# A change to a kernel

A Trainium2 kernel in raw Bass. Each change is traced through the code before it is run; then its result is given, and at the end why.

## The inputs

From the reference program:

~~~python
kernel_name = 'mk_seq_preln_d1_jaxref_r8_1a4e0c'
~~~

The reference program's inputs, by name, type and shape:

~~~text
L0_attn_x: float32 [1, 2048, 128]
L0_attn_W_spin: float32 [128, 128]
L0_attn_b_spin: float32 [128]
L0_attn_W_global: float32 [128, 128]
L0_attn_W_J: float32 [128, 128]
L0_attn_beta: float32 [1]
L0_ffn_w_ln1: float32 [128]
L0_ffn_Wq: float32 [128, 1024]
L0_ffn_Wkva: float32 [128, 48]
L0_ffn_Wkvb: float32 [16, 512]
L0_ffn_Wo: float32 [1024, 128]
L0_ffn_w_ln2: float32 [128]
L0_ffn_Wgate: float32 [128, 8]
L0_ffn_expert_bias: float32 [8]
L0_ffn_Wg: float32 [8, 128, 64]
L0_ffn_Wu: float32 [8, 128, 64]
L0_ffn_Wd: float32 [8, 64, 128]
L0_ffn_sWg: float32 [1, 128, 64]
L0_ffn_sWu: float32 [1, 128, 64]
L0_ffn_sWd: float32 [1, 64, 128]
~~~

## The kernel

This version passes the check below. Parts that the changes do not touch are left out, as marked.

~~~python
from contextlib import ExitStack
import concourse.bass as bass
from concourse import mybir
from concourse.alu_op_type import AluOpType as ALU
F32 = mybir.dt.float32
F32R = mybir.dt.float32r
U32 = mybir.dt.uint32
ACT = mybir.ActivationFunctionType
AX = mybir.AxisListType
P = 128
N = 2048
NB = N // P
GB = 4
NG = NB // GB
BANK = 512
H = 16
HG = 4
LAT = 16
ROPE = 32
NOPE = 32
KD = LAT + ROPE
VW = 32
EXPERT_BLOCKS = ((0, 4), (4, 4), (8, 4), (12, 3), (15, 1))
E = 8
EI = 64
EPS = 1e-5
BIG = 1e30
SCALE_A = 1.0 / float(P) ** 0.5
SCALE_B = 0.125
SLOTS = 16
AV_LAG = 3
Y_LAG = 2
PREP = 50
X_LAG = 8
ROW_LAG = 2
NM_LEAD = 6
ST_BANKS = (0, 1)
MX_BANKS = (2, 4, 5)
SB, MB = len(ST_BANKS), len(MX_BANKS)
def key_blocks(i):
    return [i] + list(range(i))
EARLY = 8
EMPTIES = {"lt": "dve", "xr": "act", "qp": "act", "tq": "act", "tk": "act", "nm": "act", "yt": "dve", "yn": "act", "yo": "dve",
           "hx": "act", "lg": "dve", "eg": "gate", "eu": "dve", "ec": "dve", "ed": "dve"}
def plan_layers():
    def project(i):
        return [("xr", i), ("qp", i, 0), ("qp", i, 1)]
    def stack(i):
        return [("tk", i)] + [("tq", i, g) for g in range(4)]
    def maxima(i):
        return [("mx", i, h, c) for h in range(H) for c in range(i // 4 + 1)]
    def experts(t):
        steps = [("hx", t), ("lg", t), ("eg", t, 0), ("lx", t), ("eu", t, 0), ("ra", t), ("rb", t), ("rt", t), ("eg", t, 1), ("eu", t, 1)]
        steps += [("eg", t, 2), ("eu", t, 2), ("ec", t, 0), ("eg", t, 3), ("eu", t, 3), ("ec", t, 1), ("eg", t, 4), ("eu", t, 4)]
        return steps + [("ec", t, 2), ("ec", t, 3), ("ed", t)]
    early = {}
    for n, steps in ((10, project(0)), (11, project(1) + stack(0)), (12, project(2) + stack(1)), (13, project(3) + stack(2))):
        for m, step in enumerate(steps):
            early[n, m] = step
    first, second = maxima(0), maxima(1)
    plan = []
    for n in range(NB // 2):
        plan += [("lf", n)] + first[2 * n:2 * n + 2]
    plan.append(("nr", 0))
    for n in range(NB // 2):
        plan += [("lf", NB // 2 + n)] + second[2 * n:2 * n + 2]
        if n == 1:
            plan.append(("nm", 0))
    plan += [("nr", 1), ("st", 0, 0, 0), ("nm", 1)]
    late = []
    slot = 0
    side = []
    for i in range(NB):
        tiles = [(g, j) for j in key_blocks(i) for g in range(4)]
        count = len(tiles)
        y_lag = min(Y_LAG, i + 1)
        by = max(1, count - NM_LEAD, count * 6 // 10)
        maxi = maxima(i + 1) if 1 <= i < NB - 1 else []
        if i < 2:
            maxi = maxima(2)[:H // 2] if i == 0 else maxima(2)[H // 2:]
        prep = (stack(i + 2) if 1 <= i < NB - 2 else []) + (project(i + 3) if 1 <= i < NB - 3 else [])
        prep_by = max(1, count * PREP // 100)
        starts = [first for first, _ in EXPERT_BLOCKS]
        if i in starts[1:]:
            t, start = starts.index(i) - 1, slot + AV_LAG + 4 * Y_LAG + X_LAG
            end = slot + 4 * sum(range(i + 1, i + 1 + EXPERT_BLOCKS[t + 1][1])) - 4
            steps = experts(t)
            side = [(start + (end - start) * n // len(steps), step) for n, step in enumerate(steps)]
        for n, (g, j) in enumerate(tiles):
            if slot > 0:
                plan.append(("st", i, g, j))
            if g == 3:
                wait = AV_LAG + (4 if j == i and i > 0 else 0)
                late.append((slot + wait, len(late), ("av", i, j)))
            if n == count - 1:
                for m, kind in enumerate(("yt", "yn", "yo")):
                    late.append((slot + AV_LAG + (m + 1) * y_lag, 99, (kind, i)))
            plan += [x[2] for x in sorted(late) if x[0] <= slot]
            late = [x for x in late if x[0] > slot]
            plan += maxi[min(n, by) * len(maxi) // by:min(n + 1, by) * len(maxi) // by]
            if n + 1 == by and maxi and i > 0:
                plan.append(("nr", i + 1))
            if n + 1 == min(by + ROW_LAG, count) and maxi and i > 0:
                plan.append(("nm", i + 1))
            plan += prep[min(n, prep_by) * len(prep) // prep_by:min(n + 1, prep_by) * len(prep) // prep_by]
            plan += [step for at, step in side if at == slot]
            if i == 0 and n == 1:
                plan += [("lt",), ("lh",)]
            if i == 8 and n == 24:
                plan.append(("ln",))
            if i == 8 and n == 31:
                plan.append(("ly",))
            slot += 1
    plan += [x[2] for x in sorted(late)] + experts(len(EXPERT_BLOCKS) - 1)
    spaced, gate, turns = [], None, 0
    for step in plan:
        turns += step[0] in EMPTIES
        if gate and (turns == 2 or step == ("eu",) + gate):
            spaced.append(("gc",) + gate)
            gate = None
        spaced.append(step)
        if gate and step[0] == "st":
            spaced.append(("gc",) + gate)
            gate = None
        if step[0] == "eg":
            gate, turns = step[1:], 0
    return early, spaced
def build(nc, x, w_spin, b_spin, w_global, w_j, beta, w_ln1, w_ln2, w_nope, w_all, w_kv, w_out,
          w_gate, e_bias, w_eg, w_eu, w_ed, w_sd, ident, future, iota, cos, sin, out):
    early, plan = plan_layers()
    turn, emptied, tally = {}, [], {"act": 0, "dve": 0, "gate": 0}
    all_steps = [early[at] for at in sorted(early)] + plan
    max_no, tile_no, av_no = {}, {}, {}
    for step in all_steps:
        if step[0] in EMPTIES:
            who = EMPTIES[step[0]]
            tally[who] += 1
            turn[step] = len(emptied)
            emptied.append((who, tally[who]))
        elif step[0] == "mx":
            max_no[step] = len(max_no)
        elif step[0] == "st":
            tile_no[step[1:]] = len(tile_no)
        elif step[0] == "av":
            av_no[step] = len(av_no)
    av_order = {}
    for _, i, j in av_no:
        av_order.setdefault(i, []).append(j)
    tile_keys = {n: key for key, n in tile_no.items()}
    def av_count(n):
        i, _, j = tile_keys[n]
        return av_no["av", i, j] + 1
    def chunk(i, c):
        k0, k1 = c * BANK, min((c + 1) * BANK, (i + 1) * P)
        return k0, k1, (i * P - k0 if k1 == (i + 1) * P else k1 - k0)
    ctx = ExitStack()
    with ctx:
        def sb(name, shape, dt=F32):
            return ctx.enter_context(nc.sbuf_tensor(name, shape, dt))
        def sem(name):
            return ctx.enter_context(nc.semaphore(name))
        psum = ctx.enter_context(nc.psum_tensor("psum", [P, 8, BANK], F32))
# ... lines 163 to 180 left out
        X = sb("X", [P, NB, P]); X1 = X; Y = sb("Y", [P, NB, P]); YR = sb("YR", [P, NB, P])
# ... lines 182 to 196 left out
        def take(count):
            nonlocal used
            used += count
            return region[:, used - count:used]
# ... lines 201 to 269 left out
        def tokens(t):
            return slice(t * BANK, (t + 1) * BANK)
        def group(t):
            return slice(t * GB, (t + 1) * GB)
        def expert_tokens(t):
            first, count = EXPERT_BLOCKS[t]
            return slice(first * P, (first + count) * P)
        def expert_blocks(t):
            first, count = EXPERT_BLOCKS[t]
            return slice(first, first + count)
        def bank4(b):
            return psum[:, b, :].rearrange("p (a c) -> p a c", a=GB)
        def misc(T):
            return psum[:, 7 if T < len(early) else 6 + (T - len(early)) % 2, :]
        def turn_before(T):
            E0 = len(early)
            return T - 1 if 0 < T < E0 else T - 2 if T >= E0 + 2 else None
        def wait_emptied(eng, T):
            who, count = emptied[T]
            eng.wait_ge({"act": act_emptied, "dve": dve_emptied, "gate": gate_copied}[who], count)
        HALVES = ((0, 1 + H // 2), (1 + H // 2, 1 + H))
        ROUTE_STEPS = 12
        @block.sync
        def _(sp):
            for t in range(NG):
                sp.dma_start(X[:, group(t), :], x_view[:, group(t), :]).then_inc(x_in[t], 16)
                if t == 0:
                    sp.dma_start(idn[:], ident).then_inc(idn_in, 16)
            for dst, src in first_loads:
                sp.dma_start(dst[:], src).then_inc(w_in, 16)
            for dst, src in later_loads:
                sp.dma_start(dst[:], src).then_inc(w2_in, 16)
            for step in plan:
                if step[0] == "nm":
                    i = step[1]
# ... lines 305 to 314 left out
        def _(pe):
            def transpose(dst, src):
                rows = src.shape[0]
                return nc.tensor.transpose(dst, src, idn[0:rows, 0:rows])
# ... lines 319 to 332 left out
            def spins_by_tokens(t):
                pe.wait_ge(s_ready, t + 1)
                if t < 2:
                    pe.wait_ge(xnT_ready, NG)
                else:
                    pe.wait_ge(st_ready, t - 1)
                for u in range(GB):
                    last = transpose(psum[:, 4 + t % 2, u * P:(u + 1) * P], sT[:, (GB * t + u) * P:(GB * t + u + 1) * P])
                last.then_inc(st_filled, 1)
            def absorb():
                pe.wait_ge(w2_in, W2)
                pe.wait_ge(kv_placed, 16)
                for k in range(4):
                    last = nc.tensor.matmul(psum[:, 6, k * 64:(k + 1) * 64], wnope[:, k, :], kv_diag[:, k, :], start=True, stop=True)
                last.then_inc(absorb_filled, 1)
                for k in range(4):
                    c = BANK // 2 + (k // 2) * P
                    last = nc.tensor.matmul(psum[64 * (k % 2):64 * (k % 2) + 64, 6, c:c + P], kv_diag[:, k, :],
                                            wout[:, k, :], start=True, stop=True)
                last.then_inc(absorb_filled, 1)
            def global_field():
                pe.wait_ge(mean_step, 3)
                pe.wait_ge(absorb_ready, 2)
                nc.tensor.matmul(psum[:, 6, 0:P], mean_b[:], wgl[:], start=True, stop=True).then_inc(gi_filled, 1)
            def energy(t):
                pe.wait_ge(s_ready, NG)
                if t >= 1:
                    pe.wait_ge(e_ready, t)
                nc.tensor.matmul(psum[:, 7, :], wj[:], sT[:, tokens(t)], start=True, stop=True).then_inc(e_filled, 1)
            def probs_transposed(n, k):
                pe.wait_ge(exp_done, 2 * n + 1 + k // 2)
                if 4 * n + k >= 2:
                    pe.wait_ge(pT_ready, 4 * n + k - 1)
                for m in range(4):
                    last = transpose(psum[:, 4 + k % 2, m * P:(m + 1) * P], prob[:, n % 2, (4 * k + m) * P:(4 * k + m + 1) * P])
                last.then_inc(pT_filled, 1)
            def local_field(t, m0, m1):
                pe.wait_ge(pT_ready, 16 * (t + 1))
                if t == 0 and m0 == 0:
                    pe.wait_ge(gi_ready, 1)
                if 1 <= t < NG - 1 and m0 == 0:
                    pe.wait_ge(z_ready, GB * t)
                for m in range(m0, m1):
                    last = nc.tensor.matmul(psum[:, 6 if t < NG - 1 else 3, :], s_tok[:, m, :], probT[:, t % 2, m, :],
                                            start=(m == 0), stop=(m == NB - 1))
                if m1 == NB:
                    last.then_inc(o_filled, 1)
            def local_field_by_tokens(t, dst):
                pe.wait_ge(oT_ready, t + 1)
                for u in range(GB):
                    last = transpose(dst[:, u * P:(u + 1) * P], oT[:, u * P:(u + 1) * P])
                last.then_inc(ot_filled if t < NG - 1 else filled, 1)
            def follow(step):
                kind, i = step[0], step[1] if len(step) > 1 else None
                T = turn.get(step)
                if T is not None and turn_before(T) is not None:
                    wait_emptied(pe, turn_before(T))
                if kind == "lf":
# ... lines 391 to 425 left out
                elif kind == "st":
                    _, _, g, j = step
                    n = tile_no[i, g, j]
                    if g == 0 and j == i:
                        pe.wait_ge(max_row_in, 16 * (i + 1))
                    if n >= SB:
# ... lines 432 to 437 left out
                elif kind == "av":
                    j = step[2]
                    first, final = j == av_order[i][0], j == av_order[i][-1]
                    if first:
                        pe.wait_ge(acc_emptied, i) if i >= 1 else pe.wait_ge(oT_ready, NG)
                    pe.wait_ge(tile_exp, tile_no[i, 3, j] + 1)
                    if j == i:
# ... lines 445 to 476 left out
                elif kind in ("eg", "eu"):
                    k, width = step[2], EXPERT_BLOCKS[i][1] * P
                    rows, es = (P, slice(2 * k, 2 * k + 2)) if k < 4 else (EI, slice(E, E + 1))
                    nc.tensor.matmul(misc(T)[0:rows, 0:width], (weg if kind == "eg" else weu)[:, es, :], xfT[:, expert_tokens(i)],
                                     start=True, stop=True).then_inc(filled, 1)
                elif kind == "ec":
# ... lines 483 to 487 left out
                elif kind == "ed":
                    wait_emptied(pe, turn["ec", i, 3])
                    pe.wait_ge(sd_half, 2)
                    for u in range(EXPERT_BLOCKS[i][1]):
                        for k in range(5):
                            rows = P if k < 4 else EI
                            last = nc.tensor.matmul(misc(T)[:, u * P:(u + 1) * P], hT[0:rows, k, u * P:(u + 1) * P],
                                                    wed[:, k, :] if k < 4 else wsd[:], start=(k == 0), stop=(k == 4))
                    last.then_inc(filled, 1)
            energy(0)
            spins_by_tokens(0)
            spins_by_tokens(1)
            for t in range(NG):
                for u in range(GB):
                    n = GB * t + u
                    pe.wait_ge(e_ready, t + 1)
                    for half in range(2):
                        if n >= 1:
                            pe.wait_ge(exp_done, 2 * n - 1 + half)
                        for c in (2 * half, 2 * half + 1):
                            last = nc.tensor.matmul(psum[:, c, :], eT[:, t % 2, u * P:(u + 1) * P], sT[:, tokens(c)], start=True, stop=True)
                        last.then_inc(sc_filled, 1)
                    if n == 0:
                        spins_by_tokens(2)
                        spins_by_tokens(3)
                        absorb()
                        pe.wait_ge(st_ready, NG)
                        pe.wait_ge(idr_ready, 1)
                    if n == 1:
                        global_field()
                    if u == 1 and t < NG - 1:
                        energy(t + 1)
                    if t >= 2 and u == 0:
                        local_field_by_tokens(t - 2, psum[:, 6, :])
                    for m in range(EARLY):
                        if m < 4 and n >= 1:
                            probs_transposed(n - 1, m)
                        if m >= 4 and t >= 1:
                            local_field(t - 1, 4 * u + m - 4, 4 * u + m - 3)
                        if (n, m) in early:
                            pe.wait_ge(e_ready, NG)
                            follow(early[n, m])
            for k in range(4):
                probs_transposed(NB - 1, k)
                if k == 1:
                    local_field_by_tokens(NG - 2, psum[:, 6, :])
            pe.wait_ge(exp_done, 2 * NB)
            pe.wait_ge(pT_ready, 4 * NB)
            pe.wait_ge(oT_ready, NG - 1)
            pe.wait_ge(z_ready, GB * (NG - 1))
            pe.wait_ge(const_set, 3)
            pe.wait_ge(k_one_set, 1)
            for step in plan:
                follow(step)
        @block.scalar
        def _(act):
            act.wait_ge(w_in, W1)
            for t in range(NG):
                act.wait_ge(xnT_filled, t + 1)
                nc.scalar.copy(xnT[:, tokens(t)], psum[:, 4 + t % 2, :]).then_inc(xnT_ready, 1)
            for t in range(NG):
                act.wait_ge(s_filled, t + 1)
                nc.scalar.activation(sT[:, tokens(t)], psum[:, 6 + t % 2, :], ACT.Identity, bias=bsp[:],
                                     accum_out=mean_parts[:, t:t + 1]).then_inc(s_ready, 1)
            def absorb():
                act.wait_ge(w2_in, W2)
                act.wait_ge(absorb_filled, 2)
                nc.scalar.copy(wall[:, 1:H + 1, 0:LAT], psum[:, 6, 0:H * LAT].rearrange("p (h r) -> p h r", h=H)).then_inc(absorb_ready, 1)
                nc.scalar.copy(wvo[:], psum[:, 6, BANK // 2:BANK].rearrange("p (k c) -> p k c", k=2)).then_inc(absorb_ready, 1)
            def energy(t):
                act.wait_ge(e_filled, t + 1)
                nc.scalar.mul(eT[:, t % 2, :], psum[:, 7, :], SCALE_A).then_inc(e_ready, 1)
            def probs_transposed(n, k):
                t, u = n // GB, n % GB
                if u == 0 and k == 0 and t >= 2:
                    act.wait_ge(o_filled, t - 1)
                act.wait_ge(pT_filled, 4 * n + k + 1)
                nc.scalar.copy(probT[:, t % 2, 4 * k:4 * k + 4, u * P:(u + 1) * P], bank4(4 + k % 2)).then_inc(pT_ready, 1)
            def field_tanh(t):
                wait_emptied(act, turn["lt",]) if t == NG - 1 else act.wait_ge(z_ready, GB * (t + 1))
                if t >= 1:
                    act.wait_ge(x1_ready, t)
                nc.scalar.activation(th[:], z[:], ACT.Tanh, scale=bet[:]).then_inc(th_ready, 1)
            def follow(step):
                kind, i = step[0], step[1] if len(step) > 1 else None
                T = turn.get(step)
                if T is not None and emptied[T][0] in ("act", "gate"):
                    act.wait_ge(filled, T + 1)
                if kind == "lh":
                    field_tanh(NG - 1)
                elif kind == "xr":
                    nc.scalar.activation(xrT[:, i % 2, :], misc(T)[:, 0:P], ACT.Copy, scale=ln1[:]).then_inc(act_emptied, 1)
                elif kind == "qp":
                    h0, h1 = HALVES[step[2]]
                    if i >= 1:
                        act.wait_ge(q_high, 4 * (i - 1) + 2 * step[2] + 2)
                    nc.scalar.copy(raw[:, h0:h1, :], misc(T)[:, 0:(h1 - h0) * KD].rearrange("p (h d) -> p h d", d=KD)).then_inc(act_emptied, 1)
                elif kind == "tk":
                    nc.scalar.copy(kT[0:2 * KD, 0, i * P:(i + 1) * P], misc(T)[0:2 * KD, 0:P])
                    nc.scalar.copy(kT[0:2 * KD, 1, i * P:(i + 1) * P], misc(T)[0:2 * KD, P:2 * P]).then_inc(act_emptied, 1)
                elif kind == "tq":
                    g = step[2]
                    nc.scalar.copy(qT[0:2 * KD, i % 3, g * BANK:(g + 1) * BANK], misc(T)[0:2 * KD, :]).then_inc(act_emptied, 1)
                elif kind == "nm":
                    if i >= 1:
                        act.wait_ge(max_row_in, 16 * i)
                    nc.scalar.copy(neg_maxT[:, :], misc(T)[0:H, 0:P]).then_inc(act_emptied, 1)
                elif kind == "st":
                    n = tile_no[step[1:]]
                    act.wait_ge(tile_filled, n + 1)
                    if n >= SLOTS:
                        act.wait_ge(av_done, av_count(n - SLOTS))
                    nc.scalar.activation(pb[:, n % SLOTS, :], psum[:, ST_BANKS[n % SB], :], ACT.Exp, scale=SCALE_B).then_inc(tile_exp, 1)
                elif kind == "av" and step[2] == av_order[i][-1]:
                    act.wait_ge(av_done, av_no[step] + 1)
                    if i >= 1:
                        act.wait_ge(filled, turn["yt", i - 1] + 1)
                    nc.scalar.copy(acc_s, psum[:, 3, :]).then_inc(acc_emptied, 1)
                elif kind == "yn":
                    nc.scalar.copy(yT[:], misc(T)[:, 0:2 * P].rearrange("p (k c) -> p k c", k=2)).then_inc(act_emptied, 1)
                elif kind == "hx":
                    nc.scalar.activation(xfT[:, expert_tokens(i)], misc(T)[:, 0:EXPERT_BLOCKS[i][1] * P], ACT.Copy, scale=ln2[:]).then_inc(act_emptied, 1)
                elif kind == "lx":
                    g = expert_blocks(i)
                    act.wait_ge(route, ROUTE_STEPS * i + 2)
                    nc.scalar.activation(pe_[:, g, :], lshift[:, g, :], ACT.Exp).then_inc(lexp_ready, 1)
                elif kind == "eg":
                    rows, width = P if step[2] < 4 else EI, EXPERT_BLOCKS[i][1] * P
                    if 5 * i + step[2] >= 1:
                        act.wait_ge(ga_done, 5 * i + step[2])
                    nc.scalar.activation(tg[0:rows, 0:width], misc(T)[0:rows, 0:width], ACT.Tanh, scale=0.5)
                elif kind == "gc":
                    rows, width = P if step[2] < 4 else EI, EXPERT_BLOCKS[i][1] * P
                    nc.scalar.copy(gs[0:rows, 0:width], misc(turn["eg", i, step[2]])[0:rows, 0:width]).then_inc(gate_copied, 1)
            energy(0)
            for t in range(NG):
                act.wait_ge(st_filled, t + 1)
                nc.scalar.copy(s_tok[:, group(t), :], bank4(4 + t % 2)).then_inc(st_ready, 1)
            for t in range(NG):
                for u in range(GB):
                    n = GB * t + u
                    if u == 1 and t < NG - 1:
                        energy(t + 1)
                    for m in range(4):
                        if n >= 1:
                            probs_transposed(n - 1, m)
                        if (n, m) in early:
                            follow(early[n, m])
                    act.wait_ge(bias_ready, n + 1)
                    for half in range(2):
                        nc.scalar.activation(prob[:, n % 2, half * N // 2:(half + 1) * N // 2], psum[:, 2 * half:2 * half + 2, :], ACT.Exp,
                                             bias=nbias[:, n:n + 1], accum_out=rsum2[:, n, half:half + 1]).then_inc(exp_done, 1)
                    for m in range(4, EARLY):
                        if (n, m) in early:
                            follow(early[n, m])
                    if n == 0:
                        absorb()
                    if t >= 2 and u == 0:
                        field_tanh(t - 2)
            for k in range(4):
                probs_transposed(NB - 1, k)
            field_tanh(NG - 2)
            for step in plan:
                follow(step)
        @block.vector
        def _(dve):
# ... lines 654 to 677 left out
            def mean_of_s():
                dve.wait_ge(s_ready, NG)
                nc.vector.tensor_reduce(mean_sum[:], mean_parts[:], AX.X, ALU.add).then_inc(mean_step, 1)
                dve.wait_ge(mean_step, 1)
                nc.vector.tensor_scalar(mean_sum[:], mean_sum[:], 1.0 / N, None, ALU.mult).then_inc(mean_step, 1)
                dve.wait_ge(mean_step, 2)
                nc.vector.tensor_copy(mean_b[:], mean_sum[:].to_broadcast([P, P])).then_inc(mean_step, 1)
            def field_sums(t):
                dve.wait_ge(o_filled, t + 1)
                if t >= 1:
                    dve.wait_ge(ot_filled, t)
                nc.vector.tensor_copy(oT, psum[:, 6 if t < NG - 1 else 3, :]).then_inc(oT_ready, 1)
            def field(t, by_tokens):
                dve.wait_ge(exp_done, 2 * GB * (t + 1))
                nc.vector.tensor_reduce(rsum[:, group(t)], rsum2[:, group(t), :], AX.X, ALU.add).then_inc(rden_ready, 1)
                dve.wait_ge(rden_ready, 2 * t + 1)
                nc.vector.reciprocal(rden[:, group(t)], rsum[:, group(t)]).then_inc(rden_ready, 1)
                dve.wait_ge(rden_ready, 2 * t + 2)
                dve.wait_ge(sg_ready, NG)
                if t >= 1:
                    dve.wait_ge(th_ready, t)
                for u in range(GB):
                    b = GB * t + u
                    last = nc.vector.scalar_tensor_tensor(z[:, u * P:(u + 1) * P], by_tokens[:, u * P:(u + 1) * P], rden[:, b:b + 1],
                                                          sg[:, b, :], ALU.mult, ALU.add)
                    if t < NG - 1 or u < GB - 1:
                        last.then_inc(z_ready, 1)
                return last
            def norm1(t):
                dve.wait_ge(x1_ready, t + 1)
                for b in range(GB * t, GB * t + GB):
                    nc.vector.bn_stats(stats1[:, b, :], X1[:, b, :]).then_inc(y_stats, 1)
                for b in range(GB * t, GB * t + GB):
                    dve.wait_ge(y_stats, b + 1)
                    nc.vector.bn_aggr(mom1[:, b, :], stats1[:, b, :]).then_inc(y_mom, 1)
            def norm1_out(t):
                dve.wait_ge(y_pool, 5 * t + 2)
                dve.wait_ge(y_mom, GB * (t + 1))
                for b in range(GB * t, GB * t + GB):
                    nc.vector.tensor_scalar(Y[:, b, :], X1[:, b, :], mom1[:, b, 0:1], rs1[:, b:b + 1], ALU.subtract, ALU.mult).then_inc(y_ready, 1)
            for n in range(NB):
                t, u = n // GB, n % GB
                for half in range(2):
                    dve.wait_ge(sc_filled, 2 * n + half + 1)
                    nc.vector.tensor_reduce(hmax[:, n, half:half + 1], psum[:, 2 * half:2 * half + 2, :], AX.XY, ALU.max).then_inc(max_found, 1)
                dve.wait_ge(max_found, 2 * n + 2)
                nc.vector.tensor_scalar(nbias[:, n:n + 1], hmax[:, n, 0:1], hmax[:, n, 1:2], -1.0, ALU.max, ALU.mult).then_inc(bias_ready, 1)
                if n == 0:
                    mean_of_s()
                if n == 1:
                    dve.wait_ge(gi_filled, 1)
                    nc.vector.tensor_copy(gi[:], psum[:, 6, 0:P]).then_inc(gi_ready, 1)
                if t >= 1 and u == 3:
                    field_sums(t - 1)
                if t >= 2 and u == 0:
                    dve.wait_ge(ot_filled, t - 1)
                    field(t - 2, psum[:, 6, :])
                if t >= 2 and u == 1:
                    norm1(t - 2)
                    norm1_out(t - 2)
            dve.wait_ge(ot_filled, NG - 1)
            field(NG - 2, psum[:, 6, :])
            norm1(NG - 2)
            norm1_out(NG - 2)
            route_steps = []
            def route_step(ins):
                ins.then_inc(route, 1)
                route_steps.append(ins)
                dve.wait_ge(route, len(route_steps))
            mask_marks = []
            for step in plan:
                kind, i = step[0], step[1] if len(step) > 1 else None
                T = turn.get(step)
                if kind == "lf" and i == NB - 1:
                    field_sums(NG - 1)
                elif kind == "lt":
                    dve.wait_ge(filled, T + 1)
                    field(NG - 1, misc(T)).then_inc(dve_emptied, 1)
                elif kind == "ln":
                    norm1(NG - 1)
                elif kind == "ly":
                    norm1_out(NG - 1)
                elif kind == "mx":
                    _, _, h, c = step
                    m = max_no[step]
                    k0, k1, diag = chunk(i, c)
                    dve.wait_ge(max_filled, m + 1)
                    if i >= 2:
                        dve.wait_ge(neg_max_ready, i - 1)
                    scores = psum[:, MX_BANKS[m % MB], :]
                    if diag > 0:
                        last = nc.vector.tensor_reduce(part_max[:, i % 2, h, c:c + 1], scores[:, 0:diag], AX.X, ALU.max)
                    if diag < k1 - k0:
                        if len(mask_marks) >= 2:
                            dve.wait_ge(max_emptied, mask_marks[-2])
                        spot = c + 1 if diag > 0 else c
                        last = nc.vector.tensor_tensor_reduce(out=masked[len(mask_marks) % 2][:], in0=scores[:, diag:k1 - k0], in1=fut[:], scale=1.0, scalar=-BIG,
                                                              op0=ALU.add, op1=ALU.max, accum_out=part_max[:, i % 2, h, spot:spot + 1])
                        mask_marks.append(m + 1)
                    last.then_inc(max_emptied, 1)
                elif kind == "nr":
                    spots = i // 4 + (2 if i % 4 else 1)
                    dve.wait_ge(max_emptied, max_no["mx", i, H - 1, i // 4] + 1)
                    if i >= 1:
                        dve.wait_ge(filled, turn["nm", i - 1] + 1)
                    nc.vector.tensor_reduce(neg_max[:, :], part_max[:, i % 2, :, 0:spots], AX.X, ALU.max, negate=True).then_inc(neg_max_ready, 1)
                elif kind == "yt":
                    src = misc(T)[:, :].rearrange("p (m g d) -> p m g d", m=HG, g=4)
                    dve.wait_ge(filled, T + 1)
                    if i >= 1:
                        dve.wait_ge(filled, turn["yn", i - 1] + 1)
                        wait_emptied(dve, turn["yt", i - 1])
                    nc.vector.reciprocal(yden, src[:, :, :, LAT]).then_inc(yden_ready, 1)
                    dve.wait_ge(yden_ready, i + 1)
                    nc.vector.tensor_tensor(ynorm.rearrange("p (g m) d -> p m g d", g=4), src[:, :, :, 0:LAT],
                                            yden.unsqueeze(3).to_broadcast([P, HG, 4, LAT]), ALU.mult).then_inc(dve_emptied, 1)
                elif kind == "yo":
                    dve.wait_ge(filled, T + 1)
# ... lines 796 to 800 left out
                elif kind == "lg":
# ... lines 802 to 805 left out
                    wait_emptied(dve, T)
                    route_step(nc.vector.tensor_reduce(lmax[:, g], logit[:, g, :], AX.X, ALU.max))
                    route_step(nc.vector.tensor_tensor(lshift[:, g, :], logit[:, g, :], lmax[:, g].unsqueeze(2).to_broadcast([P, count, E]), ALU.subtract))
                elif kind in ("ra", "rb", "rt"):
                    g, (first, count) = expert_blocks(i), EXPERT_BLOCKS[i]
                    iota_b = iot[:].unsqueeze(1).to_broadcast([P, count, E])
                if kind == "ra":
                    dve.wait_ge(lexp_ready, i + 1)
                    for b in range(first, first + count):
                        last = nc.vector.max(top[:, b, :], pe_[:, b, :])
                    route_step(last)
                    for b in range(first, first + count):
# ... lines 818 to 830 left out
                elif kind == "eu":
                    k, width = step[2], EXPERT_BLOCKS[i][1] * P
                    rows = P if k < 4 else EI
                    wait_emptied(dve, turn["eg", i, k])
                    if 5 * i + k >= 1:
                        wait_emptied(dve, turn["eu", (5 * i + k - 1) // 5, (5 * i + k - 1) % 5])
                    nc.vector.scalar_tensor_tensor(ga[0:rows, 0:width], tg[0:rows, 0:width], 1.0, gs[0:rows, 0:width], ALU.add, ALU.mult).then_inc(ga_done, 1)
                    dve.wait_ge(ga_done, 5 * i + k + 1)
                    dve.wait_ge(filled, T + 1)
                    if i >= 1 and k == 0:
                        dve.wait_ge(filled, turn["ed", i - 1] + 1)
                    nc.vector.tensor_tensor(hT[0:rows, k, 0:width], ga[0:rows, 0:width], misc(T)[0:rows, 0:width], ALU.mult).then_inc(dve_emptied, 1)
                elif kind == "ec":
                    k, width = step[2], EXPERT_BLOCKS[i][1] * P
                    wait_emptied(dve, turn["eu", i, k])
                    dve.wait_ge(filled, T + 1)
                    nc.vector.tensor_tensor(hT[:, k, 0:width], hT[:, k, 0:width], misc(T)[:, 0:width], ALU.mult).then_inc(dve_emptied, 1)
                elif kind == "ed":
                    count = EXPERT_BLOCKS[i][1]
                    dve.wait_ge(filled, T + 1)
                    dve.wait_ge(x1h_ready, i + 1)
                    if i >= 1:
                        dve.wait_ge(out_done[i - 1], 16)
                    nc.vector.tensor_tensor(res[:, 0:count * P].rearrange("p (b c) -> p b c", b=count),
                                            misc(T)[:, 0:count * P].rearrange("p (b c) -> p b c", b=count),
                                            x1h[:, expert_blocks(i), :], ALU.add).then_inc(dve_emptied, 1)
        @block.gpsimd
        def _(pool):
            nc.gpsimd.memset(half_neg[:], -0.5).then_inc(const_set, 1)
            nc.gpsimd.memset(val[:], 0.0).then_inc(const_set, 1)
            pool.wait_ge(const_set, 2)
            nc.gpsimd.memset(val[:, :, LAT:LAT + 1], 1.0).then_inc(const_set, 1)
            nc.gpsimd.memset(kv_diag[:], 0.0).then_inc(kv_zero, 1)
            for t in range(NG):
                g = group(t)
                pool.wait_ge(x_mom, GB * (t + 1))
                nc.gpsimd.tensor_scalar(var_e[:, g], mom[:, g, 1], EPS, None, ALU.add).then_inc(x_var, 1)
                pool.wait_ge(x_var, t + 1)
                nc.gpsimd.tensor_tensor(rstd[:, g], var_e[:, g], half_neg[:, g], ALU.pow).then_inc(x_rstd, 1)
            pool.wait_ge(gi_ready, 1)
            for t in range(NG):
                nc.gpsimd.tensor_tensor(sg[:, group(t), :], s_tok[:, group(t), :], gi[:].unsqueeze(1).to_broadcast([P, GB, P]), ALU.add).then_inc(sg_ready, 1)
            def norm1(t):
                g = group(t)
                pool.wait_ge(th_ready, t + 1)
                nc.gpsimd.tensor_tensor(X1[:, g, :], X[:, g, :], th[:].rearrange("p (b c) -> p b c", b=GB), ALU.add).then_inc(x1_ready, 1)
                pool.wait_ge(y_mom, GB * (t + 1))
                nc.gpsimd.tensor_scalar(ve1[:, g], mom1[:, g, 1], EPS, None, ALU.add).then_inc(y_pool, 1)
                pool.wait_ge(y_pool, 5 * t + 1)
                nc.gpsimd.tensor_tensor(rs1[:, g], ve1[:, g], half_neg[:, 0:GB], ALU.pow).then_inc(y_pool, 1)
                pool.wait_ge(y_pool, 5 * t + 2)
                nc.gpsimd.tensor_tensor(sq1[:, g], rs1[:, g], rs1[:, g], ALU.mult).then_inc(y_pool, 1)
                pool.wait_ge(y_pool, 5 * t + 3)
                nc.gpsimd.tensor_tensor(ms1[:, g], sq1[:, g], mom1[:, g, 1], ALU.mult).then_inc(y_pool, 1)
                pool.wait_ge(y_pool, 5 * t + 4)
                nc.gpsimd.tensor_scalar(me1[:, g], ms1[:, g], EPS, None, ALU.add).then_inc(y_pool, 1)
                pool.wait_ge(y_pool, 5 * t + 5)
                nc.gpsimd.tensor_tensor(rr1[:, g], me1[:, g], half_neg[:, 0:GB], ALU.pow).then_inc(y_rms, 1)
                pool.wait_ge(y_rms, t + 1)
                pool.wait_ge(y_ready, GB * (t + 1))
                for b in range(GB * t, GB * t + GB):
                    nc.gpsimd.tensor_scalar(YR[:, b, :], Y[:, b, :], rr1[:, b:b + 1], None, ALU.mult).then_inc(yr_ready, 1)
            def follow(step):
                kind, i = step[0], step[1] if len(step) > 1 else None
                if kind == "ln":
                    norm1(NG - 1)
                elif kind == "qp":
                    mid = LAT + ROPE // 2
                    h0, h1 = HALVES[step[2]]
                    done = 2 * i + step[2]
                    part, turned = raw[:, h0:h1, :], rot[:, h0:h1, :]
                    high, low = qs[:, h0:h1, 0, :], qs[:, h0:h1, 1, :]
                    table = lambda values: values.to_broadcast([P, h1 - h0, values.shape[2]])
                    wait_emptied(pool, turn[step])
                    if i >= 1:
                        pool.wait_ge(filled, turn["tq", i - 1, 2 * step[2] + 1] + 1)
                    nc.gpsimd.tensor_tensor(turned[:, :, 0:ROPE // 2], part[:, :, mid:KD], table(sn[:, i:i + 1, 0:ROPE // 2]), ALU.mult).then_inc(rotated, 1)
                    nc.gpsimd.tensor_tensor(turned[:, :, ROPE // 2:ROPE], part[:, :, LAT:mid], table(sn[:, i:i + 1, ROPE // 2:ROPE]), ALU.mult).then_inc(rotated, 1)
                    pool.wait_ge(rotated, 4 * done + 2)
                    nc.gpsimd.tensor_tensor(part[:, :, LAT:KD], part[:, :, LAT:KD], table(cs[:, i:i + 1, :]), ALU.mult).then_inc(rotated, 1)
                    pool.wait_ge(rotated, 4 * done + 3)
                    nc.gpsimd.tensor_tensor(part[:, :, LAT:KD], part[:, :, LAT:KD], turned, ALU.add).then_inc(rotated, 1)
                    pool.wait_ge(rotated, 4 * done + 4)
                    nc.gpsimd.tensor_scalar(high, part, 1.0, None, ALU.mult).then_inc(q_high, 1)
                    pool.wait_ge(q_high, 2 * done + 1)
                    if h0 == 0:
                        nc.gpsimd.tensor_copy(val[:, i, 0:LAT], part[:, 0, 0:LAT])
                    nc.gpsimd.tensor_tensor(low, part, high.bitcast(F32), ALU.subtract).then_inc(q_high, 1)
                    pool.wait_ge(q_high, 2 * done + 2)
                    if h0 == 0:
                        nc.gpsimd.tensor_scalar(ks[:, :, 0, :], qs[:, 0, :, :].bitcast(F32), 1.0, None, ALU.mult)
                        nc.gpsimd.tensor_scalar(ks[:, :, 1, :], qs[:, 0, :, :].bitcast(F32), 1.0, None, ALU.mult).then_inc(q_split, 1)
                elif kind == "st" and step[3] == i:
                    g = step[2]
                    n = tile_no[i, g, i]
                    pool.wait_ge(tile_exp, n + 1)
                    tile = pb[:, n % SLOTS, :].rearrange("p (h q) -> p h q", h=HG)
                    nc.gpsimd.affine_select(out=tile, in_=tile, compare_op=ALU.is_ge, fill=0.0, base=0,
                                            pattern=[[0, HG], [1, P]], channel_multiplier=-1).then_inc(tile_masked, 1)
                elif kind == "yo" and i + 1 in [first + count for first, count in EXPERT_BLOCKS]:
                    t = [first + count for first, count in EXPERT_BLOCKS].index(i + 1)
                    g = expert_blocks(t)
                    pool.wait_ge(h_mom, i + 1)
                    nc.gpsimd.tensor_tensor(ms2[:, g], mom2[:, g, 0], mom2[:, g, 0], ALU.mult).then_inc(h_pool, 1)
                    pool.wait_ge(h_pool, 4 * t + 1)
                    nc.gpsimd.tensor_tensor(ms2[:, g], ms2[:, g], mom2[:, g, 1], ALU.add).then_inc(h_pool, 1)
                    pool.wait_ge(h_pool, 4 * t + 2)
                    nc.gpsimd.tensor_scalar(ms2[:, g], ms2[:, g], EPS, None, ALU.add).then_inc(h_pool, 1)
                    pool.wait_ge(h_pool, 4 * t + 3)
                    nc.gpsimd.tensor_tensor(r2[:, g], ms2[:, g], half_neg[:, g], ALU.pow).then_inc(h_pool, 1)
                    pool.wait_ge(h_pool, 4 * t + 4)
                    for b in range(EXPERT_BLOCKS[t][0], i + 1):
                        nc.gpsimd.tensor_scalar(xn2[:, b, :], hid[:, b, :], r2[:, b:b + 1], None, ALU.mult).then_inc(xn2_ready, 1)
                    nc.gpsimd.tensor_tensor(x1h[:, g, :], X1[:, g, :], hid[:, g, :], ALU.add).then_inc(x1h_ready, 1)
                elif kind == "rt":
                    g, count = expert_blocks(i), EXPERT_BLOCKS[i][1]
                    pool.wait_ge(route, ROUTE_STEPS * (i + 1))
                    if i >= 1:
                        pool.wait_ge(filled, turn["ec", i - 1, 3] + 1)
                    wide = comb_b[:, 0:count, :].rearrange("p b (e n) -> p (b e) n", e=E)
                    narrow = comb[:, g, :].rearrange("p b e -> p (b e)").unsqueeze(2).to_broadcast([P, count * E, EI])
                    nc.gpsimd.tensor_copy(wide, narrow).then_inc(comb_ready, 1)
            for n in range(2 * GB, NB):
                if n % GB == 1:
                    norm1(n // GB - 2)
                for m in range(EARLY):
                    if (n, m) in early:
                        follow(early[n, m])
            norm1(NG - 2)
            for step in plan:
                follow(step)
_OUT = [((1, 2048, 128), "float32")]
def kernel(**inputs):
    import numpy as _np
    import concourse.bacc as _bacc
    from concourse import mybir as _mybir
    from concourse.bass_utils import run_bass_kernel_spmd as _run
    a = {k: _np.asarray(v) for k, v in inputs.items()}
    wq = a["L0_ffn_Wq"].reshape(P, H, 64)
    wkva = a["L0_ffn_Wkva"]
    pairs_first = _np.concatenate([_np.arange(0, ROPE, 2), _np.arange(1, ROPE, 2)])
    w_all = _np.zeros((P, H + 1, KD), _np.float32)
    w_all[:, 1:, LAT:] = wq[:, :, NOPE + pairs_first]
    w_all[:, 0, :LAT] = wkva[:, :LAT]
    w_all[:, 0, LAT:] = wkva[:, LAT + pairs_first]
    by_quarter = lambda w: w.reshape(4, P, -1).transpose(1, 0, 2)
    w_nope = by_quarter(wq[:, :, :NOPE].transpose(1, 2, 0).reshape(H * NOPE, P))
    w_kv = by_quarter(a["L0_ffn_Wkvb"].T)
    w_out = by_quarter(a["L0_ffn_Wo"].reshape(H, 64, P)[:, :NOPE].reshape(H * NOPE, P))
    with_shared = lambda w, s: _np.concatenate([w, s]).transpose(1, 0, 2)
    freqs = (_np.float32(1.0) / _np.float32(100000.0) ** (_np.arange(0, ROPE, 2, dtype=_np.float32) / _np.float32(ROPE))).astype(_np.float32)
    ang = _np.outer(_np.arange(N, dtype=_np.float32), freqs).astype(_np.float32)
    c, s = _np.cos(ang), _np.sin(ang)
    by_block = lambda t: t.reshape(NB, P, ROPE).transpose(1, 0, 2)
    cos = by_block(_np.concatenate([c, c], 1))
    sin = by_block(_np.concatenate([-s, s], 1))
    column = lambda v: v.reshape(P, 1)
    arrays = {
        "x": a["L0_attn_x"].reshape(N, P),
        "w_spin": a["L0_attn_W_spin"].T, "b_spin": column(a["L0_attn_b_spin"]), "w_global": a["L0_attn_W_global"].T,
        "w_j": a["L0_attn_W_J"].T, "beta": _np.broadcast_to(a["L0_attn_beta"], (P, 1)),
        "w_ln1": column(a["L0_ffn_w_ln1"]), "w_ln2": column(a["L0_ffn_w_ln2"]),
        "w_nope": w_nope, "w_all": w_all, "w_kv": w_kv, "w_out": w_out,
        "w_gate": a["L0_ffn_Wgate"], "e_bias": _np.broadcast_to(a["L0_ffn_expert_bias"], (P, E)),
        "w_eg": with_shared(a["L0_ffn_Wg"], a["L0_ffn_sWg"]), "w_eu": with_shared(a["L0_ffn_Wu"], a["L0_ffn_sWu"]),
# ... lines 996 to 1001 left out
    for name, v in arrays.items():
        v = _np.ascontiguousarray(v)
        maps[f"in_{name}"] = v
        args.append(nc.dram_tensor(f"in_{name}", v.shape, _mybir.dt.from_np(v.dtype), kind="ExternalInput").ap())
    args.append(nc.dram_tensor("out_0", (N, P), _mybir.dt.float32, kind="ExternalOutput").ap())
# ... lines 1007 to 1010 left out
~~~

## The check

Each version is built for the chip and then run in the instruction-level simulator with its race detector on. The run must end, and the outputs must be finite and agree with the reference within bounds. A version can fail by a data race, a semaphore race, a deadlock, NaN or inf, wrong values, a read of memory that it has not written, or a refusal by the build. The simulator fills memory that was never written with NaN and refuses most reads of bytes that still belong to an earlier tile.

## Change 1, to the kernel above

~~~diff
--- before.py
+++ after.py
@@ -39,7 +39,8 @@
 SB, MB = len(ST_BANKS), len(MX_BANKS)
 def key_blocks(i):
     return [i] + list(range(i))
-EARLY = 8
+EARLY = 9
+NORM_AT = {(3, 3): [("ln", 2)], (3, 7): [("ly", 2)], (8, 24): [("ln", 3)], (8, 31): [("ly", 3)]}
 EMPTIES = {"lt": "dve", "xr": "act", "qp": "act", "tq": "act", "tk": "act", "nm": "act", "yt": "dve", "yn": "act", "yo": "dve",
            "hx": "act", "lg": "dve", "eg": "gate", "eu": "dve", "ec": "dve", "ed": "dve"}
 def plan_layers():
@@ -54,9 +55,11 @@
         steps += [("eg", t, 2), ("eu", t, 2), ("ec", t, 0), ("eg", t, 3), ("eu", t, 3), ("ec", t, 1), ("eg", t, 4), ("eu", t, 4)]
         return steps + [("ec", t, 2), ("ec", t, 3), ("ed", t)]
     early = {}
-    for n, steps in ((10, project(0)), (11, project(1) + stack(0)), (12, project(2) + stack(1)), (13, project(3) + stack(2))):
-        for m, step in enumerate(steps):
-            early[n, m] = step
+    for i in range(4):
+        for m, step in enumerate(project(i)):
+            early[i + 10, m] = step
+        for m, step in enumerate(stack(i) if i < 3 else []):
+            early[i + 11, m + 4] = step
     first, second = maxima(0), maxima(1)
     plan = []
     for n in range(NB // 2):
@@ -74,7 +77,7 @@
         tiles = [(g, j) for j in key_blocks(i) for g in range(4)]
         count = len(tiles)
         y_lag = min(Y_LAG, i + 1)
-        by = max(1, count - NM_LEAD, count * 6 // 10)
+        by = max(count - NM_LEAD, count * 4 // 10) if i > 0 else count
         maxi = maxima(i + 1) if 1 <= i < NB - 1 else []
         if i < 2:
             maxi = maxima(2)[:H // 2] if i == 0 else maxima(2)[H // 2:]
@@ -106,10 +109,7 @@
             plan += [step for at, step in side if at == slot]
             if i == 0 and n == 1:
                 plan += [("lt",), ("lh",)]
-            if i == 8 and n == 24:
-                plan.append(("ln",))
-            if i == 8 and n == 31:
-                plan.append(("ly",))
+            plan += NORM_AT.get((i, n), [])
             slot += 1
     plan += [x[2] for x in sorted(late)] + experts(len(EXPERT_BLOCKS) - 1)
     spaced, gate, turns = [], None, 0
@@ -522,7 +522,7 @@
                     for m in range(EARLY):
                         if m < 4 and n >= 1:
                             probs_transposed(n - 1, m)
-                        if m >= 4 and t >= 1:
+                        if 4 <= m < 8 and t >= 1:
                             local_field(t - 1, 4 * u + m - 4, 4 * u + m - 3)
                         if (n, m) in early:
                             pe.wait_ge(e_ready, NG)
@@ -737,8 +737,6 @@
                     norm1_out(t - 2)
             dve.wait_ge(ot_filled, NG - 1)
             field(NG - 2, psum[:, 6, :])
-            norm1(NG - 2)
-            norm1_out(NG - 2)
             route_steps = []
             def route_step(ins):
                 ins.then_inc(route, 1)
@@ -754,9 +752,9 @@
                     dve.wait_ge(filled, T + 1)
                     field(NG - 1, misc(T)).then_inc(dve_emptied, 1)
                 elif kind == "ln":
-                    norm1(NG - 1)
+                    norm1(i)
                 elif kind == "ly":
-                    norm1_out(NG - 1)
+                    norm1_out(i)
                 elif kind == "mx":
                     _, _, h, c = step
                     m = max_no[step]
@@ -870,10 +868,12 @@
             pool.wait_ge(gi_ready, 1)
             for t in range(NG):
                 nc.gpsimd.tensor_tensor(sg[:, group(t), :], s_tok[:, group(t), :], gi[:].unsqueeze(1).to_broadcast([P, GB, P]), ALU.add).then_inc(sg_ready, 1)
-            def norm1(t):
+            def residual1(t):
                 g = group(t)
                 pool.wait_ge(th_ready, t + 1)
                 nc.gpsimd.tensor_tensor(X1[:, g, :], X[:, g, :], th[:].rearrange("p (b c) -> p b c", b=GB), ALU.add).then_inc(x1_ready, 1)
+            def norm1(t):
+                g = group(t)
                 pool.wait_ge(y_mom, GB * (t + 1))
                 nc.gpsimd.tensor_scalar(ve1[:, g], mom1[:, g, 1], EPS, None, ALU.add).then_inc(y_pool, 1)
                 pool.wait_ge(y_pool, 5 * t + 1)
@@ -892,8 +892,10 @@
                     nc.gpsimd.tensor_scalar(YR[:, b, :], Y[:, b, :], rr1[:, b:b + 1], None, ALU.mult).then_inc(yr_ready, 1)
             def follow(step):
                 kind, i = step[0], step[1] if len(step) > 1 else None
-                if kind == "ln":
-                    norm1(NG - 1)
+                if kind == "lh":
+                    residual1(NG - 1)
+                elif kind == "ln":
+                    norm1(i)
                 elif kind == "qp":
                     mid = LAT + ROPE // 2
                     h0, h1 = HALVES[step[2]]
@@ -952,11 +954,12 @@
                     nc.gpsimd.tensor_copy(wide, narrow).then_inc(comb_ready, 1)
             for n in range(2 * GB, NB):
                 if n % GB == 1:
+                    residual1(n // GB - 2)
                     norm1(n // GB - 2)
                 for m in range(EARLY):
                     if (n, m) in early:
                         follow(early[n, m])
-            norm1(NG - 2)
+            residual1(NG - 2)
             for step in plan:
                 follow(step)
 _OUT = [((1, 2048, 128), "float32")]
~~~

### Trace

1. The hunks, in order.
   - Constants: `EARLY` 8→9, plus `NORM_AT` for `ln`/`ly` of groups 2 and 3.
   - `early`: `project(i)` at (i+10, 0..2), `stack(i)` at (i+11, 4..8). Touches bank 7, `raw`, `kT`, `qT`, `filled`, `act_emptied`.
   - `by`: spacing of `mx`, hence `nr`/`nm` (banks 2, 4, 5, `part_max`, `neg_max`).
   - `NORM_AT.get` replaces the two fixed appends.
   - PE: `4 <= m < 8` on `local_field`.
   - DVE: `norm1(2)`, `norm1_out(2)` leave the preamble; `ln`/`ly` take `i`.
   - Pool: `norm1` is split into `residual1` (`X1`, `x1_ready`) and the rest; `lh` runs `residual1(3)`; the preamble ends in `residual1(2)`.

2. Turn order of the early steps. Sorted keys give n=10: xr0, qp00, qp01; n=11: project(1) at m=0..2, tk0 at 4, tq0 at 5..8; n=12: project(2), stack(1); n=13: project(3), stack(2). That is 12+15=27 steps in the old order, so every early T and the 27 behind `misc` are unchanged. PE walks m=0..8. Act walks 0..3, then the exp, then `range(4, EARLY)`. Pool walks `range(EARLY)`. All three reach m=8, so tq(i,3) is not lost. The guard keeps `local_field` at four chunks per n: at u=3, m=7 gives 15..16, with m1 == NB. Without it m=8 would give m0=16; the guard closes that.

3. Can Act moving tk behind the exp block PE? At n=11 PE issues scores(11) first, then the four `probs_transposed(10, m)`, then tk0 at m=4, and waits at tq(0,0) for tk0 to be emptied. Act needs pT_filled of block 10 (issued at m=0..3) and bias_ready 12. DVE produces the bias from sc_filled 23 and 24, incremented before the m loop. Act then runs exp(11) and copies tk0. DVE's `field_sums(1)` comes after the bias, so it does not hold it up. At n=12, xr2 waits for tq(0,3), which Act empties after exp(11), before its n=12 work. No cycle.

4. Pool in the early part. qp(1,0) waits for tq(0,1), filled at n=11 m=6. Act's qp(2,0) at n=12 m=1 waits `q_high` 6, from qp(1,0). These depend only on n=11 work. At n=13 Pool runs `residual1(1)`, which waits th_ready 2. Act gives it at n=12 after stack(1), whose tk needs qp(1,·) only. Act's qp(3,0) needs qp(2,0), which Pool runs at n=12 before the residual. It closes. Bank 7 is also written by `energy`, but the last one is at n=9, before any early step.

5. `by`, by hand. i=0: count 4, by 4, two `mx` per tile from the first half of maxima(2); no `nr` since i=0. i=1: count 8, by max(2,3)=3; slices 0:2, 2:5, 5:8, then empty; nr2 at n=2, nm2 at n=4. i=2: count 12, by max(6,4)=6; 16 maxima in n=0..5, nr3 at n=5, nm3 at n=7. i=3: max(10,6)=10 as before; i=8: 30 as before. For larger i, count−6 governs both versions. So every maximum is emitted once, and `nr` follows the last `mx` of its row. nm2 precedes st(2,0,2), which waits max_row_in 48.

6. Does the earlier `nr`/`nm` break reuse? nr2 waits `filled` of nm1, which read the previous `neg_max`. mx of row 3 waits neg_max_ready 2; of row 2, neg_max_ready 1: `part_max` slots are therefore free. `masked` still waits on `mask_marks[-2]`. nm2 on Act waits max_row_in 32 before rewriting `neg_maxT`. The destination of the row DMA and Sync's waits are left out (lines 305 to 314); nm3 is one tile earlier than before, well past row 0's tiles.

7. Who supplies x1_ready now? Pool: residual1(0), (1) at n=9, 13; residual1(2) before the plan; residual1(3) at `lh`. Counts 1..4 in group order. Act's `field_tanh(3)` waits x1_ready 3 before overwriting `th`: residual1(2) is outside the plan, so it does not depend on `ln`. Had it stayed inside `norm1(2)`, `lh` at slot 1 would wait for i=3. Pool at `lh` waits th_ready 4, which Act's own `lh` gives after DVE's `lt`; DVE's field(3) needs th_ready 3, from Act before the plan. No return edge to Pool's later work.

8. Does residual1(3) read and write safely so early? `X1 = X`; it adds `th` in place on blocks 12..15, ordered by th_ready 4. Among the printed readers, DVE's `norm1(3)` waits x1_ready 4, and `x1h` of blocks 12..15 comes on Pool after Pool's own `norm1(3)`, whose wait for y_mom 16 DVE meets only after its wait for x1_ready 4. Reads of X before that serve the first normalization, which finished before `s_ready` and thus before the tanh chain.

9. ln 2 at (3,3), ly 2 at (3,7): 16 tiles, so both places exist. DVE norm1(2) waits x1_ready 3, already given. y_mom rises to 12; Pool's norm1(2) waits 12, then y_pool 11, 12 and on. DVE's `norm1_out(2)` waits y_pool 12. Pool then stands at `y_ready` 12 until DVE reaches ly. Could anything between wait on Pool work behind this block?
   - Masks: st(3,g,3) are tiles n=0..3 and are appended before `NORM_AT` at n=3, so all four `affine_select` precede Pool's ln.
   - prep at i=3: 8 items over prep_by 8, so stack(5) at n=0..4, xr6 at 5, qp60 at 6, qp61 at 7. Stack(5) needs qp(5,·), run at i=2. Act's qp60 waits q_high 22, qp61 waits 24: both from project(5). Pool's qp6 runs late, but tk(6) comes at i=4.
   - DVE between them: `mx` of row 4, and yt2 at n=4. yo2 falls at n=8, after ly. None of the printed waits there names a Pool semaphore.
   - experts(0) start at i=4.
   The question of a cycle closes with the plan order itself.

10. Consumers of group 2. Blocks 8..11 enter through project(8) at i=5, after ly at (3,7). PE's `xr` branch is left out, but Pool's yr_ready is still incremented in block order 0..15. Group 3 stays at (8,24) and (8,31) ahead of project(12) at i=9; project(11) at i=8 ends by n=17. y_stats, y_mom, y_pool and y_rms are still advanced in order t=0..3, so the counts `5 * t + k` match.

11. Waits lost from the preamble. DVE no longer waits x1_ready 3 and y_pool 12 before the plan. Its first plan work is `mx`, which waits max_filled from PE, and PE waits exp_done 32, pT_ready 64, oT_ready 3 and z_ready 12 first. `z` is rewritten in field(3), which waits th_ready 3. `oT` in field_sums(3) waits ot_filled 3. Pool's first plan work waits tile_exp or th_ready. Aliasing inside `region` is left out; no printed line shows it resting on the removed waits.

12. No operand is new: the residual add, `bn_stats`, `pow` and copies keep their engine, memory and shape. `ln`/`ly` are not in `EMPTIES`, so they leave `turn` and `filled` untouched, and no printed PE or Act branch matches them.

13. Weighing. The riskiest change is Pool standing between ln 2 and ly 2. The mask order at (3,3) and q_high 22/24 from project(5) close it. The split residual closes the `lh` wait. No fault was found; the forecast is a pass, with the remaining doubt on the left-out Sync and PE lines.

Verdict before the run: it passes the check (chance of passing: 86 in 100).

### Result

The version passed the check.

## Why change 1 passed

A near version deadlocked:

~~~text
DeadlockException: Deadlock detected!
simulate(): machine quiescent with 27 timeline(s) still parked — deadlock:
  core 0 I-1132: parked on SemWait { wait: SyncWait { sync_type: semaphore, id: 158, ant_name: Some("tile_exp"), wait_mode: sem_ge_imm, wait_value: Some(3), wait_reg: None }, receive_overhead_ns: 29 }
  core 0 I-12209: parked on SemWait { wait: SyncWait { sync_type: semaphore, id: 158, ant_name: Some("tile_exp"), wait_mode: sem_ge_imm, wait_value: Some(3), wait_reg: None }, receive_overhead_ns: 35 }
[cut]
~~~

From that version to this one:

~~~diff
--- before.py
+++ after.py
@@ -869,8 +869,10 @@
             for t in range(NG):
                 nc.gpsimd.tensor_tensor(sg[:, group(t), :], s_tok[:, group(t), :], gi[:].unsqueeze(1).to_broadcast([P, GB, P]), ALU.add).then_inc(sg_ready, 1)
-            def norm1(t):
+            def residual1(t):
                 g = group(t)
                 pool.wait_ge(th_ready, t + 1)
                 nc.gpsimd.tensor_tensor(X1[:, g, :], X[:, g, :], th[:].rearrange("p (b c) -> p b c", b=GB), ALU.add).then_inc(x1_ready, 1)
+            def norm1(t):
+                g = group(t)
                 pool.wait_ge(y_mom, GB * (t + 1))
                 nc.gpsimd.tensor_scalar(ve1[:, g], mom1[:, g, 1], EPS, None, ALU.add).then_inc(y_pool, 1)
@@ -891,5 +893,7 @@
             def follow(step):
                 kind, i = step[0], step[1] if len(step) > 1 else None
-                if kind == "ln":
+                if kind == "lh":
+                    residual1(NG - 1)
+                elif kind == "ln":
                     norm1(i)
                 elif kind == "qp":
@@ -951,8 +955,10 @@
             for n in range(2 * GB, NB):
                 if n % GB == 1:
+                    residual1(n // GB - 2)
                     norm1(n // GB - 2)
                 for m in range(EARLY):
                     if (n, m) in early:
                         follow(early[n, m])
+            residual1(NG - 2)
             for step in plan:
                 follow(step)
~~~

The easiest place to break was the residual add of group 2. In Act's plan, `lh` stands after the second score tile, and `field_tanh(3)` there waits `x1_ready` 3 before it overwrites `th`. That third increment comes from Pool's add for group 2. The line that keeps it in time is `residual1(NG - 2)` before Pool's `for step in plan:`. It needs only `th_ready` 3, which Act gives before its own plan.

The near version kept the add inside `norm1`, reached for group 2 only at `("ln", 2)`, at (3, 3). By then Pool must have masked the diagonal tiles of blocks 0 to 3. Act stopped at `lh` with tiles 0 and 1 done, so `tile_exp` stood at 2. Pool's mask for st(0, 2, 0) waits `pool.wait_ge(tile_exp, n + 1)` with n = 2, that is 3, the value in the message. Act waited for Pool and Pool for Act.

One of the two parked instructions is likely that mask; the other is likely PE's score tile 4, whose wait is left out.

The same split moves group 3's add to `lh`, where `th_ready` 4 comes from Act's own `lh`. The rule, in-order queues whose waits must not close a cycle, comes from the code and the message.

The trace in hindsight. The forecast was right. Step 7 decided it: it saw that the add left inside `norm1(2)` would make `lh` "wait for i=3", which is the cycle that the near version ran into. Step 13 ranked the span from ln 2 to ly 2 first, but it also gave the split as the line that closes the `lh` wait.

Steps 6, 8, 10 and 11 leaned on left-out parts: Sync's waits, the first normalization, PE's `xr` branch and the aliasing in `region`. The pass settles those doubts for the simulator; nothing was run on a chip.

To carry over. When part of a helper is deferred to a later plan step, check each semaphore that the helper raises against earlier waits on the other queues. Here `x1_ready` was needed at `lh`, long before the normalization that followed it.
